# A change to a kernel

A Trainium2 kernel in Tile for eight cores. Each change is traced through the code before it is run; then its result is given, and at the end why.

## The inputs

From the reference program:

~~~python
kernel_name = 'mk_seq_preln_d1_jaxref_r4_bbb792'
~~~

The reference program's inputs, by name, type and shape, before any split over the cores:

~~~text
L0_attn_x: bfloat16 [1, 2048, 512]
L0_attn_ln1_g: bfloat16 [512]
L0_attn_ln1_b: bfloat16 [512]
L0_attn_ln2_g: bfloat16 [512]
L0_attn_ln2_b: bfloat16 [512]
L0_attn_tm_decay: bfloat16 [512]
L0_attn_tm_first: bfloat16 [512]
L0_attn_tm_mk: bfloat16 [1, 1, 512]
L0_attn_tm_mv: bfloat16 [1, 1, 512]
L0_attn_tm_mr: bfloat16 [1, 1, 512]
L0_attn_Wk: bfloat16 [512, 512]
L0_attn_Wv: bfloat16 [512, 512]
L0_attn_Wr: bfloat16 [512, 512]
L0_attn_Wo: bfloat16 [512, 512]
L0_attn_cm_mk: bfloat16 [1, 1, 512]
L0_attn_cm_mr: bfloat16 [1, 1, 512]
L0_attn_Wkey: bfloat16 [2048, 512]
L0_attn_Wval: bfloat16 [512, 2048]
L0_attn_Wcr: bfloat16 [512, 512]
L0_ffn_w_gate_up: bfloat16 [4096, 512]
L0_ffn_w_down: bfloat16 [512, 2048]
~~~

## The kernel

This version passes the check below. Parts that the changes do not touch are left out, as marked.

~~~python
import numpy as np
import concourse.bass as bass
from concourse import mybir
from concourse.libnrt import PhysicalAddress, get_dma_mask_from_physical, logical_to_physical_core_id
from concourse.masks import make_identity
DT = mybir.dt.bfloat16
F32 = mybir.dt.float32
ALU = mybir.AluOpType
ACTF = mybir.ActivationFunctionType
EPS = 1e-5
G8 = [list(range(8))]
def input_shard_spec():
# ... lines 13 to 17 left out
def kernel(tc, ins, outs):
# ... lines 19 to 28 left out
    ):
        ident = cp.tile([128, 128], DT, name="ident")
        make_identity(nc, ident[:])
        def psum(name, shape=(128, 512), dt=F32):
            return pp.tile(list(shape), dt, name=name, tag="ps")
        mask_d = nc.inline_tensor(
            np.concatenate([np.zeros((1, 128)), np.ones((7, 128))]).astype(np.float32), name="mask_c"
        )
        c8 = np.zeros((8, 28), np.float32)
        for k in range(4):
            c8[0:4, k] = c8[4:8, 4 + k] = 1.0 / 512
            c8[k, 8 + 2 * k : 10 + 2 * k] = 1, 0
            c8[4 + k, 8 + 2 * k : 10 + 2 * k] = 0, 1
            c8[k, 16 + 2 * k : 18 + 2 * k] = -1, 0
            c8[4 + k, 16 + 2 * k : 18 + 2 * k] = 1, -1
            c8[4 + k, 24 + k] = 1
        c8_d = nc.inline_tensor(c8, name="c8_c")
        misc = pm.tile([128, 512], F32, name="misc")
        xh = ap.tile([8, 128], DT, name="xh")
        xt = [ap.tile([128, 512], DT, name=f"x{h}") for h in range(2)]
        names = [["ln1_g", "ln1_b", "tm_mr", "tm_mv"], ["ln2_g", "ln2_b", "cm_mk", "cm_mr"]]
        prm = [[cp.tile([128, 128], DT, name=f"prm{s}{i}") for i in range(4)] for s in range(2)]
        for s, i in ((0, 0), (0, 1), (0, 2), (0, 3), (1, 0), (1, 1), (1, 2), (1, 3)):
            nc.vector.memset(prm[s][i][:], 0.0)
        def load_param(eng, s, i):
            v = ins["L0_attn_" + names[s][i]]
            v = v[:] if len(v.shape) == 1 else v[0, 0, :]
            eng.dma_start(out=prm[s][i][0:4, :], in_=v.rearrange("(c p) -> c p", p=128))
        def wt(name, src, rows, cols):
            t = wp.tile([128, cols // 128, rows], DT, name=name)
            nc.sync.dma_start_transpose(out=t[:], in_=src)
            return t
        wr = [wt("wr0", ins["L0_attn_Wr"][0:256, :], 256, 512)]
        nc.scalar.preload_act_table_set("silu_and_others")
        h8 = cp.tile([8, 28], F32, name="h8")
        nc.gpsimd.dma_start(out=h8[:], in_=c8_d[:, :])
        load_param(nc.sync, 0, 0)
        load_param(nc.sync, 0, 2)
        load_param(nc.gpsimd, 0, 3)
        pid = nc.scalar.partition_id()
        nc.scalar.dma_start(out=xt[0][:], in_=x[0, bass.ds(pid * 256, 128), :])
        nc.scalar.dma_start(
            out=xh[:], in_=x[0, bass.ds(((pid + 7) & 7) * 256 + 254, 2), :].rearrange("r (k p) -> (r k) p", k=4)
        )
        nc.scalar.dma_start(out=xt[1][:], in_=x[0, bass.ds(pid * 256 + 128, 128), :])
        load_param(nc.scalar, 1, 0)
        mask = cp.tile([128, 1], F32, name="mask")
        nc.gpsimd.dma_start(
            out=mask[:], in_=mask_d[bass.ds(nc.gpsimd.partition_id(), 1), :].rearrange("a p -> p a")
        )
        load_param(nc.gpsimd, 0, 1)
        load_param(nc.gpsimd, 1, 1)
        load_param(nc.gpsimd, 1, 3)
        nhalf = cp.tile([128, 1], F32, name="nhalf")
        nc.vector.memset(nhalf[:], -0.5)
        avg = cp.tile([128, 128], F32, name="avg")
        nc.vector.memset(avg[:], 1.0 / 512)
        def warm_up(n):
# ... lines 87 to 93 stand in the diff
        wcr = wt("wcr", ins["L0_attn_Wcr"][:, :], 512, 512)
        wval = [wt(f"wval{j}", ins["L0_attn_Wval"][:, 1024 * j : 1024 * j + 1024], 512, 1024) for j in range(2)]
        wg, wu = [], []
        for j in range(2):
            wg.append(wt(f"wg{j}", ins["L0_ffn_w_gate_up"][1024 * j : 1024 * j + 1024, :], 1024, 512))
            wu.append(wt(f"wu{j}", ins["L0_ffn_w_gate_up"][2048 + 1024 * j : 2048 + 1024 * j + 1024, :], 1024, 512))
        wd = [wt(f"wd{j}", ins["L0_ffn_w_down"][:, 1024 * j : 1024 * j + 1024], 512, 1024) for j in range(2)]
        ET = mybir.EngineType
        with tc.manual_schedule(engines={ET.PE, ET.DVE, ET.Activation, ET.Pool}):
            par, parm, mixb = [None] * 2, [None] * 2, [[None] * 2 for _ in range(2)]
            def params(s):
                pps = misc[:, 128 + 16 * s : 144 + 16 * s]
                for i in range(4):
                    c = 128 + 16 * s + 4 * i
                    nc.tensor.matmul(misc[:, c : c + 4], prm[s][i][:], ident[:, 0:4], start=True, stop=True)
                return pps
            def keep_params(s, pps):
                par[s] = cp.tile([128, 16], F32, name=f"par{s}")
                nc.scalar.copy(par[s][:], pps)
            ohm = cp.tile([128, 4, 130], DT, name="ohm")
            sel8 = cp.tile([128, 2, 4], DT, name="sel8")
            turner = cp.tile([128, 258], DT, name="turner")
            def spreads():
                nc.vector.tensor_copy(turner[:, 2:130], ident[:])
                nc.vector.memset(turner[:, 0:2], 0.0)
                nc.vector.tensor_tensor(turner[:, 130:258], ident[:], turner[:, 1:129], ALU.subtract)
            def spread(s, i, nm):
                ps = psum(nm)
                for k in range(4):
                    nc.tensor.matmul(
                        ps[:, 128 * k : 128 * k + 128],
                        ident[:, k : k + 1].to_broadcast([128, 128]),
                        prm[s][i][:],
                        start=True,
                        stop=True,
                    )
                return ps
            def keep(ps, nm):
                t = cp.tile([128, 512], DT, name=nm)
                nc.scalar.copy(t[:], ps[:])
                return t
            def mix_weights(s, i):
                mixb[s][i] = cp.tile([128, 4, 128], DT, name=f"mixb{s}{i}")
                nc.gpsimd.tensor_copy(
                    mixb[s][i][:], par[s][:, 8 + 4 * i : 12 + 4 * i].unsqueeze(2).to_broadcast([128, 4, 128])
                )
            def masked_params(s):
                parm[s] = cp.tile([128, 8], F32, name=f"parm{s}")
                nc.vector.tensor_scalar(parm[s][:], par[s][:, 0:8], mask[:], None, ALU.mult)
            def aggregate(st, n, nm):
                mv = kp.tile([128, 2], F32, name=f"mv{nm}")
                nc.vector.bn_aggr(mv[:n], st[:n].rearrange("p a b -> p (a b)"))
                return mv
            def moments(srcs, n, nm):
                st = kp.tile([128, len(srcs), 6], F32, name=f"st{nm}")
                for i, src in enumerate(srcs):
                    nc.vector.bn_stats(st[:n, i, :], src)
                return aggregate(st, n, nm)
            def stats(srcs, n, e, nm):
                return finish_stats(moments(srcs, n, nm), n, e, nm)
            def finish_stats(mv, n, e, nm):
                ve = kp.tile([128, 1], F32, name=f"ve{nm}")
                rs = kp.tile([128, 1], F32, name=f"rs{nm}")
                nc.vector.tensor_scalar(ve[:n], mv[:n, 1:2], e, None, ALU.add)
                nc.gpsimd.tensor_tensor(rs[:n], ve[:n], nhalf[:n], ALU.pow)
                return mv, rs
            def first_scale(var, n, nm, of=1.0):
                ve = kp.tile([128, 1], F32, name=f"ve{nm}")
                rs = [kp.tile([128, 1], F32, name=f"rs{nm}{i}") for i in range(2)]
                nc.vector.tensor_scalar(ve[:n], var, (1.0 + EPS) * of, EPS * EPS, ALU.mult, ALU.add)
                nc.gpsimd.tensor_tensor(rs[0][:n], ve[:n], nhalf[:n], ALU.pow)
                return rs
            def second_variance(var, n, nm, of=1.0):
                ve = kp.tile([128, 1], F32, name=f"vf{nm}")
                nc.vector.tensor_scalar(ve[:n], var, 0.25 * of, 0.25 * EPS, ALU.mult, ALU.add)
                return ve
            def neg_mean(mv, rs, n, i, nm):
                t = kp.tile([128, 1], F32, name=f"nm{nm}")
                nc.vector.scalar_tensor_tensor(t[:n], mv[:n, 0:1], -1.0, rs[i][:n], ALU.mult, ALU.mult)
                return t
            def affine(dst, src, n, nmr, rs, i):
                nc.scalar.activation(dst, src, ACTF.Identity, bias=nmr[:n], scale=rs[i][:n])
            def normed(src, n, mv, rs, nm):
                z = kp.tile([128, 512], DT, name=f"z{nm}")
                nc.vector.tensor_scalar(z[:n], src, mv[:n, 0:1], rs[:n], ALU.subtract, ALU.mult)
                return z
            def flip(z):
                zps = [psum("zp", (128, 2, 128), DT) for _ in range(2)]
                for k in range(4):
                    nc.tensor.transpose(zps[k // 2][:, k % 2, :], z[:, 128 * k : 128 * k + 128], ident[:])
                return zps
            def turn_gain(zt, c0, xg, dt):
                for k in range(4):
                    nc.tensor.matmul(
                        zt[k // 2][:, k % 2, 0 : c0 + 129],
                        xg[:, 128 * k : 128 * k + 128],
                        dt[:, 1 - c0 : 130],
                        start=k % 2 == 0,
                        stop=False,
                    )
            def turn_bias(zt, c0, s, rows):
                for k in range(4):
                    nc.tensor.matmul(
                        zt[k // 2][:, k % 2, 0 : c0 + 129],
                        prm[s][1][:],
                        rows(k),
                        start=False,
                        stop=False,
                    )
            def turn_mix(zt, c0, xm, dt, last=False):
                for k in range(4):
                    nc.tensor.matmul(
                        zt[k // 2][:, k % 2, c0 : c0 + 128],
                        xm[:, 128 * k : 128 * k + 128],
                        dt[:, 130:258],
                        start=False,
                        stop=last and k % 2 == 1,
                    )
            def scaled_turner(rs, nm):
                dt = kp.tile([128, 258], DT, name=f"dt{nm}")
                nc.vector.tensor_scalar(dt[:], turner[:], rs[:], None, ALU.mult)
                return dt
            def centred(dst, src, mv, gain):
                nc.vector.scalar_tensor_tensor(dst[:], src, mv[:, 0:1], gain[:], ALU.subtract, ALU.mult)
            def two_banks(nm):
                return [psum(nm, (128, 2, 256)) for _ in range(2)]
            def put(dst, c0, zps, s, between=()):
                if s is None:
                    nc.vector.tensor_copy(dst[:, 0:2, c0 : c0 + 128], zps[0][:])
                    nc.scalar.copy(dst[:, 2:4, c0 : c0 + 128], zps[1][:])
                    return
                p = par[s]
                todo = list(between)
                for k in (0, 2, 1, 3):
                    d, zk, g, b = dst[:, k, c0 : c0 + 128], zps[k // 2][:, k % 2, :], p[:, k : k + 1], p[:, 4 + k : 5 + k]
                    if k < 2:
                        nc.vector.tensor_scalar(d, zk, g, b, ALU.mult, ALU.add)
                        if todo:
                            todo.pop(0)()
                    else:
                        nc.scalar.activation(d, zk, ACTF.Identity, bias=b, scale=g)
            def cols(t, s, j, n):
                return t[s][:, 4 * j : 4 * j + 4].unsqueeze(2).to_broadcast([128, 4, n])
            def diff(d, h, n):
                nc.vector.tensor_tensor(d[:, :, 0:n], h[:, :, 1 : n + 1], h[:, :, 0:n], ALU.subtract)
            def mix(dst, h, d, mb, between=None):
                t = kp.tile([128, 4, 128], DT, name="mixt")
                nc.vector.tensor_tensor(t[:], d[:], mb[:], ALU.mult)
                if between:
                    between()
                nc.vector.tensor_tensor(dst[:], t[:], h[:, :, 0:128], ALU.add)
            hT = ap.tile([128, 4, 129], DT, name="hT")
            dT = ap.tile([128, 4, 128], DT, name="dT")
            mrA = ap.tile([128, 4, 130], DT, name="mrA")
            mvA = ap.tile([128, 4, 129], DT, name="mvA")
            mrB = ap.tile([128, 4, 128], DT, name="mrB")
            mvB = ap.tile([128, 4, 128], DT, name="mvB")
            rvT = ap.tile([128, 4, 257], DT, name="rvT")
            x0 = [ap.tile([128, 512], DT, name=f"x0_{h}") for h in range(2)]
            h2T = ap.tile([128, 4, 129], DT, name="h2T")
            d2T = ap.tile([128, 4, 128], DT, name="d2T")
            mkh = [ap.tile([128, 4, 129 - h], DT, name=f"mk{h}") for h in range(2)]
# ... lines 256 to 266 stand in the diff
                            w[b // 2][:, k, 128 * (b % 2) : 128 * (b % 2) + 128]
                            if type(w) is list
                            else w[:, k, 128 * b : 128 * b + 128],
                            m[:, k, 0:n],
                            start=k == 0,
                            stop=k == 3,
                        )
                return pss
            def gate_r(rps, n, q):
                th = kp.tile([128, 2, 129], DT, name=f"th{q}")
                nc.scalar.activation(th[:, :, 0:n], rps[q][:, :, 0:n], ACTF.Tanh, scale=0.5)
                return [th]
            def gated(ths, vps, c0, n, qs=(0, 1)):
                for q in qs:
                    nc.vector.scalar_tensor_tensor(
                        rvT[:, 2 * q : 2 * q + 2, c0 : c0 + n], ths[q][:, :, 0:n], 1.0, vps[q][:, :, 0:n], ALU.add, ALU.mult
                    )
            def out_proj(h):
                c0 = 1 + 128 * h
                ops = [psum("op", (128, 256)) for _ in range(2)]
                for i in range(2):
                    f = slice(256 * i, 256 * i + 256)
                    nc.tensor.matmul(ops[i][:], ident[:], x0[h][:, f], start=True, stop=False)
                    for k in range(4):
                        nc.tensor.matmul(ops[i][:], rvT[:, k, c0 : c0 + 128], wo[:, k, f], start=False, stop=k == 3)
                return ops
            def ln2_moments(h, ops, st, i):
                nc.vector.bn_stats(st[:, i, :], ops[i][:])
                nc.scalar.copy(x2[h][:, 256 * i : 256 * i + 256], ops[i][:])
            warm_up(20)
            spreads()
            nc.vector.tensor_copy(sel8[:], ident[:, 0:4].unsqueeze(1).to_broadcast([128, 2, 4]))
            nc.vector.tensor_copy(ohm[:], ident[:, 0:4].unsqueeze(2).to_broadcast([128, 4, 130]))
            m0 = moments([xt[0][:]], 128, "a0")
            r0 = first_scale(m0[:, 1:2], 128, "a0")
            junk = kp.tile([8, 128], F32, name="junk")
            tot = kp.tile([8, 1], F32, name="tot")
            neg = kp.tile([8, 1], F32, name="neg")
# ... lines 305 to 310 stand in the diff
            ve0 = second_variance(m0[:, 1:2], 128, "a0")
# ... lines 312 to 323 stand in the diff
                nc.tensor.matmul(
                    p8[0:8, 128 * i : 128 * i + 128],
                    sel8[:].rearrange("p h k -> p (h k)"),
                    prm[0][r][:],
                    start=True,
# ... lines 329 to 355 stand in the diff
                    nc.tensor.matmul(z[:, 0:2], a8[:], de[:, 2 * k : 2 * k + 2], start=False, stop=False)
                    nc.tensor.matmul(z[:, 0:2], b8[i][:], de[:, 8 + 2 * k : 10 + 2 * k], start=False, stop=k % 2 == 1)
            def corrections(zt, i):
                for k in range(4):
# ... lines 360 to 422 stand in the diff
            for b in range(4):
                for k in range(4):
                    nc.tensor.matmul(
                        misc[:, 164 + b : 165 + b],
                        wo[:, k, 128 * b : 128 * b + 128],
                        rvT[:, k, 0:1],
                        start=False,
                        stop=b == 3 and k == 3,
                    )
            x2h = kp.tile([128, 4], F32, name="x2h")
            sumh = kp.tile([128, 1], F32, name="sumh")
            meanh, varh = misc[:, 168:169], misc[:, 169:170]
            dh = kp.tile([128, 4], F32, name="dh")
# ... lines 436 to 505 stand in the diff
                                kps[:, 128 * b4 : 128 * b4 + 128],
                                wkey[j][:, k, 128 * b : 128 * b + 128],
                                mkh[h][:, k, 0:128],
                                start=k == 0,
                                stop=k == 3,
                            )
                    bb = 8 * j + 4 * q
                    nc.scalar.activation(
                        kkT[:, bb : bb + 4, 128 * h : 128 * h + 128], kps[:].rearrange("p (b t) -> p b t", b=4), ACTF.Silu
                    )
            def recept(h):
                cps = psum("cps")
                for k in range(4):
                    nc.tensor.matmul(cps[:], mch[h][:, k, :], wcr[:, k, :], start=k == 0, stop=k == 3)
                nc.scalar.activation(thc[h][:], cps[:], ACTF.Tanh, scale=0.5)
            y = [ap.tile([128, 512], F32, name=f"y{h}") for h in range(2)]
            z3T = ap.tile([128, 4, 256], DT, name="z3T")
            def value(h, between=None):
                vps = psum("vps")
                for k in range(16):
                    if k == 13 and between:
                        between()
                    nc.tensor.matmul(
                        vps[:], kkT[:, k, 128 * h : 128 * h + 128], wval[k // 8][:, k % 8, :], start=k == 0, stop=k == 15
                    )
                return vps
            def ln3(h, vps):
                sk = kp.tile([128, 512], F32, name="sk")
                nc.vector.scalar_tensor_tensor(sk[:], thc[h][:], 1.0, vps[:], ALU.add, ALU.mult)
# ... lines 535 to 542 stand in the diff
            mix(mch[1], h2T, d2T, mixb[1][1])
            for h in range(2):
                nc.vector.scalar_tensor_tensor(xx2[h][:], x2[h][:], 0.5, xt[h][:], ALU.mult, ALU.add)
            key(1, 0)
            key(1, 1)
            vA = value(0)
            recept(1)
            zA = ln3(0, vA)
            vB = value(1, lambda: put(z3T, 0, flip(zA), None))
            zB = ln3(1, vB)
            aT = ap.tile([128, 16, 256], DT, name="aT")
            def gated_up(h, j):
                for q in range(2):
                    gps = psum("gps")
                    ups = psum("ups")
                    for ps, w in ((gps, wg[j]), (ups, wu[j])):
                        for b4 in range(4):
                            b = 4 * q + b4
                            for k in range(4):
                                nc.tensor.matmul(
                                    ps[:, 128 * b4 : 128 * b4 + 128],
                                    w[:, k, 128 * b : 128 * b + 128],
                                    z3T[:, k, 128 * h : 128 * h + 128],
                                    start=k == 0,
                                    stop=k == 3,
                                )
                    sg = kp.tile([128, 512], DT, name="sg")
                    nc.scalar.activation(sg[:], gps[:], ACTF.Silu)
                    bb = 8 * j + 4 * q
                    nc.vector.tensor_tensor(
                        aT[:, bb : bb + 4, 128 * h : 128 * h + 128],
                        sg[:].rearrange("p (b t) -> p b t", b=4),
                        ups[:].rearrange("p (b t) -> p b t", b=4),
                        ALU.mult,
                    )
            pieces = [(0, 0, 512), (1, 0, 256), (1, 256, 256)]
            ov = out[0, :, :].rearrange("(r h p) f -> h p r f", r=8, h=2)
            every = [ap.tile([128, 8, n], DT, name=f"every{i}") for i, (h, c, n) in enumerate(pieces)]
            def down(h, c, n):
                dps = psum("dps")
                for k in range(16):
                    nc.tensor.matmul(
                        dps[:, 0:n],
                        aT[:, k, 128 * h : 128 * h + 128],
                        wd[k // 8][:, k % 8, c : c + n],
                        start=k == 0,
                        stop=k == 15,
                    )
                res = ap.tile([128, n], DT, name=f"res{h}{c}")
                nc.vector.tensor_tensor(res[:], dps[:, 0:n], y[h][:, c : c + n], ALU.add)
                return res
            gated_up(0, 0)
            zps = flip(zB)
            put(z3T, 128, zps, None)
# ... lines 597 to 621 left out
~~~

## The check

Each version is built for the chip and then run in the instruction-level simulator with its race detector on. The run must end, and the outputs must be finite and agree with the reference within bounds. A version can fail by a data race, a semaphore race, a deadlock, NaN or inf, wrong values, a read of memory that it has not written, or a refusal by the build. The simulator fills memory that was never written with NaN and refuses most reads of bytes that still belong to an earlier tile. Tile gives a tile its slot at its first write; tiles of one tag take their slots in the order in which the code first writes them, while other ready work may be reordered; a deadlock over slots is found when the kernel is built. The race detector takes semaphore waits and drains, with what follows from them, as order. Queue order serves between TensorE's matmuls and transposes, except in the row-tile case below; on another engine it does not order a compute instruction's write after an earlier compute instruction's read, whatever the distance. It also counts as data races, when nothing orders them, two engines on one PSUM bank and 32-partition quadrant, reads included; two matmuls from different row tiles of one tiling mode into one bank and quadrant; and two Pool instructions in which different Q7 cores both read or both write the same 16 partitions, the cores being counted from each operand's start partition. A wait on an engine's compute instruction covers its earlier compute instructions. Most reads of SBUF or PSUM bytes last written under another tensor's name are refused, padding included.

## Change 1, to the kernel above

~~~diff
--- before.py
+++ after.py
@@ -87,7 +87,6 @@
             for i in range(n):
                 nc.tensor.matmul(misc[:, 0:128], ident[:], ident[:], start=True, stop=True)
         wr.append(wt("wr1", ins["L0_attn_Wr"][256:512, :], 256, 512))
-        load_param(nc.scalar, 1, 2)
         wv = wt("wv", ins["L0_attn_Wv"][:, :], 512, 512)
         wo = wt("wo", ins["L0_attn_Wo"][:, :], 512, 512)
         wkey = [wt(f"wkey{j}", ins["L0_attn_Wkey"][1024 * j : 1024 * j + 1024, :], 1024, 512) for j in range(2)]
@@ -256,11 +255,11 @@
             mch = [ap.tile([128, 4, 128], DT, name=f"mc{h}") for h in range(2)]
             x2 = [ap.tile([128, 512], F32, name=f"x2_{h}") for h in range(2)]
             xx2 = [ap.tile([128, 512], F32, name=f"xx2_{h}") for h in range(2)]
-            def proj(w, m, n, nm, between=None):
+            def proj(w, m, n, nm, between={}):
                 pss = [psum(nm, (128, 2, 256)) for _ in range(2)]
                 for b in range(4):
-                    if b == 2 and between:
-                        between()
+                    if b in between:
+                        between[b]()
                     for k in range(4):
                         nc.tensor.matmul(
                             pss[b // 2][:, b % 2, 0:n],
@@ -305,6 +304,7 @@
             ssq = kp.tile([8, 1], F32, name="ssq")
             m8, v8 = misc[0:8, 160:161], misc[0:8, 161:162]
             nc.scalar.activation(junk[:], xh[:], ACTF.Identity, accum_out=tot[:])
+            load_param(nc.scalar, 1, 2)
             g_ps = spread(0, 0, "g_ps")
             nc.tensor.matmul(m8, h8[:, 0:8], tot[:], start=True, stop=True)
             nc.vector.tensor_scalar(neg[:], m8, -1.0, None, ALU.mult)
@@ -312,12 +312,6 @@
             mr_ps = spread(0, 2, "mr_ps")
             nc.scalar.activation(junk[:], xh[:], ACTF.Square, bias=neg[:], accum_out=ssq[:])
             mr_bc = keep(mr_ps, "mr_bc")
-            rb = [kp.tile([128, 128], DT, name=f"rb{i}") for i in range(2)]
-            cr = kp.tile([128, 4], DT, name="cr")
-            inv = kp.tile([128, 1], F32, name="inv")
-            nc.gpsimd.tensor_tensor(ohm[:, :, 1], ohm[:, :, 1], mask[:].to_broadcast([128, 4]), ALU.mult)
-            nc.gpsimd.tensor_scalar(inv[:], mask[:], -1.0, 1.0, ALU.mult, ALU.add)
-            nc.gpsimd.tensor_tensor(cr[:], ident[:, 0:4], inv[:].to_broadcast([128, 4]), ALU.mult)
             mv_ps = spread(0, 3, "mv_ps")
             p8 = psum("p8")
             for i, r in enumerate((0, 2, 3)):
@@ -329,27 +323,38 @@
                     stop=True,
                 )
             nc.tensor.matmul(v8, h8[:, 0:8], ssq[:], start=True, stop=True)
-            pps0 = params(0)
-            warm_up(6)
             xg = ap.tile([128, 512], DT, name="xg")
             xm = [ap.tile([128, 512], DT, name=f"xm{i}") for i in range(2)]
             centred(xg, xt[0][:], m0, g_ps)
             dt0 = scaled_turner(r0[0], "0")
+            veh = kp.tile([8, 1], F32, name="veh")
+            rh = kp.tile([8, 1], F32, name="rh")
+            vh2 = kp.tile([8, 1], F32, name="vh2")
+            rh2 = kp.tile([8, 1], F32, name="rh2")
+            nc.vector.tensor_scalar(veh[:], v8, 1.0 + EPS, EPS * EPS, ALU.mult, ALU.add)
             a8 = kp.tile([8, 128], DT, name="a8")
             b8 = [kp.tile([8, 128], DT, name=f"b8{i}") for i in range(2)]
             nc.vector.scalar_tensor_tensor(a8[:], xh[:], neg[:], p8[0:8, 0:128], ALU.add, ALU.mult)
-            veh = kp.tile([8, 1], F32, name="veh")
-            rh = kp.tile([8, 1], F32, name="rh")
-            nc.vector.tensor_scalar(veh[:], v8, 1.0 + EPS, EPS * EPS, ALU.mult, ALU.add)
+            nc.vector.tensor_scalar(vh2[:], v8, 0.25, 0.25 * EPS, ALU.mult, ALU.add)
+            rb = [kp.tile([128, 128], DT, name=f"rb{i}") for i in range(2)]
+            cr = kp.tile([128, 4], DT, name="cr")
+            inv = kp.tile([128, 1], F32, name="inv")
+            nc.gpsimd.tensor_tensor(ohm[:, :, 1], ohm[:, :, 1], mask[:].to_broadcast([128, 4]), ALU.mult)
             nc.gpsimd.tensor_tensor(rh[:], veh[:], nhalf[:8], ALU.pow)
+            nc.gpsimd.tensor_scalar(inv[:], mask[:], -1.0, 1.0, ALU.mult, ALU.add)
+            nc.gpsimd.tensor_tensor(cr[:], ident[:, 0:4], inv[:].to_broadcast([128, 4]), ALU.mult)
+            nc.gpsimd.tensor_tensor(r0[1][:], ve0[:], nhalf[:], ALU.pow)
+            nc.gpsimd.tensor_tensor(rh2[:], vh2[:], nhalf[:8], ALU.pow)
+            zr, zv = two_banks("zr"), two_banks("zv")
+            turn_gain(zr, 1, xg, dt0)
+            turn_gain(zv, 1, xg, dt0)
+            pps0 = params(0)
             nc.vector.tensor_tensor(xm[0][:], xg[:], mr_bc[:], ALU.mult)
             mv_bc = keep(mv_ps, "mv_bc")
             keep_params(0, pps0)
-            for i in range(2):
-                nc.gpsimd.tensor_tensor(rb[i][:], prm[0][1][:], prm[0][2 + i][:], ALU.mult)
-            nc.gpsimd.tensor_tensor(r0[1][:], ve0[:], nhalf[:], ALU.pow)
+            mix_weights(0, 0)
+            mix_weights(0, 1)
             de = kp.tile([8, 16], DT, name="de")
-            zr, zv = two_banks("zr"), two_banks("zv")
             def edges(zt, i):
                 for k in range(4):
                     z = zt[k // 2][:, k % 2, :]
@@ -360,63 +365,53 @@
                     nc.tensor.matmul(
                         zt[k // 2][:, k % 2, 1:2], rb[i][:], cr[:, k : k + 1], start=False, stop=False
                     )
-            turn_gain(zr, 1, xg, dt0)
             turn_mix(zr, 1, xm[0], dt0)
+            for i in range(2):
+                nc.vector.tensor_tensor(b8[i][:], a8[:], p8[0:8, 128 + 128 * i : 256 + 128 * i], ALU.mult)
+            nc.vector.tensor_scalar(de[:], h8[:, 8:24], rh[:], mask[:8], ALU.mult, ALU.mult)
+            for i in range(2):
+                nc.vector.tensor_tensor(rb[i][:], prm[0][1][:], prm[0][2 + i][:], ALU.mult)
             turn_bias(zr, 1, 0, lambda k: ohm[:, k, :])
-            nc.vector.tensor_tensor(b8[0][:], a8[:], p8[0:8, 128:256], ALU.mult)
-            nc.vector.tensor_scalar(de[:], h8[:, 8:24], rh[:], mask[:8], ALU.mult, ALU.mult)
+            turn_bias(zv, 1, 0, lambda k: ohm[:, k, :])
             corrections(zr, 0)
             edges(zr, 0)
-            turn_gain(zv, 1, xg, dt0)
-            turn_bias(zv, 1, 0, lambda k: ohm[:, k, :])
             corrections(zv, 1)
             nc.vector.tensor_tensor(xm[1][:], xg[:], mv_bc[:], ALU.mult)
+            turn_mix(zv, 1, xm[1], dt0)
+            edges(zv, 1)
+            nc.vector.tensor_copy(mrA[:, 0:2, :], zr[0][:, :, 0:130])
+            nc.scalar.copy(mrA[:, 2:4, :], zr[1][:, :, 0:130])
+            nc.vector.tensor_copy(mvA[:, 0:2, :], zv[0][:, :, 0:129])
+            nc.scalar.copy(mvA[:, 2:4, :], zv[1][:, :, 0:129])
             st1 = kp.tile([128, 1, 6], F32, name="sta1")
             nc.vector.bn_stats(st1[:, 0, :], xt[1][:])
-            nc.vector.tensor_copy(mrA[:, 0:2, :], zr[0][:, :, 0:130])
-            nc.scalar.copy(mrA[:, 2:4, :], zr[1][:, :, 0:130])
-            nc.vector.tensor_tensor(b8[1][:], a8[:], p8[0:8, 256:384], ALU.mult)
-            turn_mix(zv, 1, xm[1], dt0)
-            edges(zv, 1)
             rps0 = proj(wr, mrA, 129, "rp")
-            nc.vector.tensor_copy(mvA[:, 0:2, :], zv[0][:, :, 0:129])
-            nc.scalar.copy(mvA[:, 2:4, :], zv[1][:, :, 0:129])
+            nm0 = neg_mean(m0, r0, 128, 1, "0")
+            nmh = kp.tile([8, 1], F32, name="nmh")
+            nc.vector.tensor_tensor(nmh[:], neg[:], rh2[:], ALU.mult)
             m1 = aggregate(st1, 128, "a1")
             r1 = first_scale(m1[:, 1:2], 128, "a1")
-            nm0 = neg_mean(m0, r0, 128, 1, "0")
-            affine(x0[0][:], xt[0][:], 128, nm0, r0, 1)
-            vh2 = kp.tile([8, 1], F32, name="vh2")
-            rh2 = kp.tile([8, 1], F32, name="rh2")
-            nc.vector.tensor_scalar(vh2[:], v8, 0.25, 0.25 * EPS, ALU.mult, ALU.add)
             ve1 = second_variance(m1[:, 1:2], 128, "a1")
-            z = normed(xt[1][:], 128, m1, r1[0], "b")
-            nc.gpsimd.tensor_tensor(rh2[:], vh2[:], nhalf[:8], ALU.pow)
-            mix_weights(0, 0)
+            nc.gpsimd.tensor_tensor(r1[1][:], ve1[:], nhalf[:], ALU.pow)
             nc.gpsimd.tensor_copy(hT[:, :, 0], mrA[:, :, 129])
-            nc.gpsimd.tensor_tensor(r1[1][:], ve1[:], nhalf[:], ALU.pow)
-            mix_weights(0, 1)
             sel1 = cp.tile([8, 4], DT, name="sel1")
             nc.gpsimd.tensor_copy(sel1[:], h8[:, 24:28])
-            zps = flip(z)
-            nmh = kp.tile([8, 1], F32, name="nmh")
-            nc.vector.tensor_tensor(nmh[:], neg[:], rh2[:], ALU.mult)
+            affine(x0[0][:], xt[0][:], 128, nm0, r0, 1)
+            vps0 = proj(wv, mvA, 129, "vp")
             ths0 = gate_r(rps0, 129, 0) + gate_r(rps0, 129, 1)
             x0h = kp.tile([8, 128], DT, name="x0h")
             nc.scalar.activation(x0h[:], xh[:], ACTF.Identity, bias=nmh[:], scale=rh2[:])
-            vps0 = proj(wv, mvA, 129, "vp")
+            gated(ths0, vps0, 0, 129, (0,))
+            z = normed(xt[1][:], 128, m1, r1[0], "b")
+            gated(ths0, vps0, 0, 129, (1,))
+            zps = flip(z)
+            g2_ps = spread(1, 0, "g2_ps")
             mk_ps = spread(1, 2, "mk_ps")
-            mc_ps = spread(1, 3, "mc_ps")
-            g2_ps = spread(1, 0, "g2_ps")
             pps1 = params(1)
             put(hT, 1, zps, 0)
-            diff(dT, hT, 128)
-            gated(ths0, vps0, 0, 129)
-            nm1 = neg_mean(m1, r1, 128, 1, "1")
+            g2_bc = keep(g2_ps, "g2_bc")
             keep_params(1, pps1)
-            g2_bc = keep(g2_ps, "g2_bc")
             mk_bc = keep(mk_ps, "mr_bc")
-            affine(x0[1][:], xt[1][:], 128, nm1, r1, 1)
-            mix(mrB, hT, dT, mixb[0][0])
             opA = out_proj(0)
             ohp = misc[:, 164:168]
             nc.tensor.matmul(ohp, x0h[:], sel1[:], start=True, stop=False)
@@ -436,70 +431,103 @@
             sqh = kp.tile([128, 4], F32, name="sqh")
             ssh = kp.tile([128, 1], F32, name="ssh")
             stA = kp.tile([128, 2, 6], F32, name="stb0")
-            mix(mvB, hT, dT, mixb[0][1], lambda: ln2_moments(0, opA, stA, 0))
+            nm1 = neg_mean(m1, r1, 128, 1, "1")
+            ln2_moments(0, opA, stA, 0)
+            diff(dT, hT, 128)
+            masked_params(1)
+            mix(mrB, hT, dT, mixb[0][0], lambda: ln2_moments(0, opA, stA, 1))
             nc.vector.tensor_scalar(x2h[:], ohp, 1.0, 0.0, ALU.mult, ALU.add, accum_out=sumh[:])
-            ln2_moments(0, opA, stA, 1)
-            masked_params(1)
-            mc_bc = keep(mc_ps, "mv_bc")
             mA = aggregate(stA, 128, "b0")
-            rps1 = proj(wr, mrB, 128, "rp", lambda: nc.tensor.matmul(meanh, avg[:], sumh[:], start=True, stop=True))
             mA, rA = finish_stats(mA, 128, 4 * EPS, "b0")
-            om = kp.tile([128, 2, 4], F32, name="om")
+            def halo_variance():
+                nc.vector.tensor_scalar(dh[:], x2h[:], meanh, None, ALU.subtract)
+                nc.vector.scalar_tensor_tensor(sqh[:], dh[:], 1.0, dh[:], ALU.mult, ALU.mult, accum_out=ssh[:])
+                nc.tensor.matmul(varh, avg[:], ssh[:], start=True, stop=True)
+            rps1 = proj(
+                wr,
+                mrB,
+                128,
+                "rp",
+                {
+                    1: lambda: nc.tensor.matmul(meanh, avg[:], sumh[:], start=True, stop=True),
+                    3: halo_variance,
+                },
+            )
+            om = kp.tile([128, 4], F32, name="om")
+            dm = kp.tile([128, 4], F32, name="dm")
             nb = kp.tile([128, 4], F32, name="nb")
-            nc.gpsimd.tensor_scalar(om[:], par[1][:, 8:16].rearrange("p (i k) -> p i k", i=2), -1.0, 1.0, ALU.mult, ALU.add)
+            nc.gpsimd.tensor_scalar(om[:], par[1][:, 8:12], -1.0, 1.0, ALU.mult, ALU.add)
+            nc.gpsimd.tensor_tensor(dm[:], par[1][:, 12:16], par[1][:, 8:12], ALU.subtract)
             nc.gpsimd.tensor_tensor(nb[:], parm[1][:, 4:8], par[1][:, 4:8], ALU.subtract)
+            affine(x0[1][:], xt[1][:], 128, nm1, r1, 1)
             xg2 = ap.tile([128, 512], DT, name="xg")
-            xm2 = [ap.tile([128, 512], DT, name=f"xm{i}") for i in range(2)]
-            nc.vector.tensor_scalar(dh[:], x2h[:], meanh, None, ALU.subtract)
-            nc.vector.scalar_tensor_tensor(sqh[:], dh[:], 1.0, dh[:], ALU.mult, ALU.mult, accum_out=ssh[:])
-            ths1 = gate_r(rps1, 128, 0) + gate_r(rps1, 128, 1)
+            xm2 = ap.tile([128, 512], DT, name="xm0")
+            dg = kp.tile([128, 4], F32, name="dg")
+            vareh = kp.tile([128, 1], F32, name="vareh")
+            rsh = kp.tile([128, 1], F32, name="rsh")
+            eh = kp.tile([128, 2, 4], F32, name="eh")
+            centred(xg2, x2[0][:], mA, g2_bc)
+            dt2 = scaled_turner(rA, "2")
+            zk = two_banks("zk")
+            turn_gain(zk, 0, xg2, dt2)
+            turn_bias(zk, 0, 1, lambda k: ident[:, k : k + 1].to_broadcast([128, 129]))
+            nc.vector.tensor_tensor(xm2[:], xg2[:], mk_bc[:], ALU.mult)
+            turn_mix(zk, 0, xm2, dt2, True)
+            nc.vector.tensor_scalar(vareh[:], varh, 4 * EPS, None, ALU.add)
+            nc.vector.tensor_tensor(dg[:], dh[:], parm[1][:, 0:4], ALU.mult)
+            nc.gpsimd.tensor_tensor(rsh[:], vareh[:], nhalf[:], ALU.pow)
+            nc.gpsimd.tensor_tensor(sqh[:], dg[:], rsh[:].to_broadcast([128, 4]), ALU.mult)
+            nc.gpsimd.tensor_tensor(sqh[:], sqh[:], nb[:], ALU.add)
+            nc.gpsimd.tensor_tensor(eh[:, 0, :], om[:], sqh[:], ALU.mult)
+            nc.gpsimd.tensor_tensor(eh[:, 1, :], dm[:], sqh[:], ALU.mult)
             mix_weights(1, 0)
             mix_weights(1, 1)
-            zk = two_banks("zk")
-            vps1 = proj(wv, mvB, 128, "vp", lambda: nc.tensor.matmul(varh, avg[:], ssh[:], start=True, stop=True))
-            vareh = kp.tile([128, 1], F32, name="vareh")
-            rsh = kp.tile([128, 1], F32, name="rsh")
-            centred(xg2, x2[0][:], mA, g2_bc)
-            dt2 = scaled_turner(rA, "2")
-            turn_gain(zk, 0, xg2, dt2)
-            nc.vector.tensor_tensor(xm2[0][:], xg2[:], mk_bc[:], ALU.mult)
-            turn_bias(zk, 0, 1, lambda k: ident[:, k : k + 1].to_broadcast([128, 129]))
-            turn_mix(zk, 0, xm2[0], dt2, True)
-            dg = kp.tile([128, 4], F32, name="dg")
-            nc.vector.tensor_tensor(dg[:], dh[:], parm[1][:, 0:4], ALU.mult)
-            nc.vector.tensor_scalar(vareh[:], varh, 4 * EPS, None, ALU.add)
-            nc.gpsimd.tensor_tensor(rsh[:], vareh[:], nhalf[:], ALU.pow)
-            eh = kp.tile([128, 2, 4], F32, name="eh")
-            nc.gpsimd.tensor_tensor(sqh[:], dg[:], rsh[:].to_broadcast([128, 4]), ALU.mult)
-            nc.gpsimd.tensor_tensor(sqh[:], sqh[:], nb[:], ALU.add)
-            nc.gpsimd.tensor_tensor(eh[:], om[:], sqh[:].unsqueeze(1).to_broadcast([128, 2, 4]), ALU.mult)
+            ths1 = gate_r(rps1, 128, 0) + gate_r(rps1, 128, 1)
+            mix(mvB, hT, dT, mixb[0][1])
+            vps1 = proj(wv, mvB, 128, "vp")
+            nc.vector.tensor_copy(mkh[0][:, 0:2, :], zk[0][:, :, 0:129])
+            nc.scalar.copy(mkh[0][:, 2:4, :], zk[1][:, :, 0:129])
+            nc.vector.tensor_tensor(mkh[0][:, :, 0], mkh[0][:, :, 0], eh[:, 0, :], ALU.add)
+            nc.gpsimd.tensor_copy(h2T[:, :, 0], mkh[0][:, :, 128])
             gated(ths1, vps1, 129, 128)
-            opB = out_proj(1)
-            def evacuate(dst, zt, i, n):
-                nc.vector.tensor_copy(dst[:, 0:2, 0:n], zt[0][:, :, 0:n])
-                nc.scalar.copy(dst[:, 2:4, 0:n], zt[1][:, :, 0:n])
-                nc.vector.tensor_tensor(dst[:, :, 0], dst[:, :, 0], eh[:, i, :], ALU.add)
-            evacuate(mkh[0], zk, 0, 129)
-            nc.gpsimd.tensor_copy(h2T[:, :, 0], mkh[0][:, :, 128])
-            nc.vector.tensor_tensor(xm2[1][:], xg2[:], mc_bc[:], ALU.mult)
-            zc = two_banks("zc")
-            turn_gain(zc, 0, xg2, dt2)
-            turn_bias(zc, 0, 1, lambda k: ident[:, k : k + 1].to_broadcast([128, 129]))
-            turn_mix(zc, 0, xm2[1], dt2, True)
             stB = kp.tile([128, 2, 6], F32, name="stb1")
-            for i in range(2):
-                ln2_moments(1, opB, stB, i)
-            mB, rB = finish_stats(aggregate(stB, 128, "b1"), 128, 4 * EPS, "b1")
-            evacuate(mch[0], zc, 1, 128)
-            zB = normed(x2[1][:], 128, mB, rB, "b")
+            box = []
+            def second_half():
+                opB = out_proj(1)
+                zd = two_banks("zd")
+                for k in range(4):
+                    nc.tensor.matmul(
+                        zd[k // 2][:, k % 2, 0:128],
+                        xg2[:, 128 * k : 128 * k + 128],
+                        dt2[:, 130:258],
+                        start=k % 2 == 0,
+                        stop=k % 2 == 1,
+                    )
+                for i in range(2):
+                    ln2_moments(1, opB, stB, i)
+                mB, rB = finish_stats(aggregate(stB, 128, "b1"), 128, 4 * EPS, "b1")
+                def recept_input(ks):
+                    for k in ks:
+                        nc.vector.scalar_tensor_tensor(
+                            mch[0][:, k, :],
+                            zd[k // 2][:, k % 2, 0:128],
+                            dm[:, k : k + 1],
+                            mkh[0][:, k, 0:128],
+                            ALU.mult,
+                            ALU.add,
+                        )
+                recept_input((0, 1, 2))
+                box.append(normed(x2[1][:], 128, mB, rB, "b"))
+                recept_input((3,))
+                nc.vector.tensor_tensor(mch[0][:, :, 0], mch[0][:, :, 0], eh[:, 1, :], ALU.subtract)
             kkT = ap.tile([128, 16, 256], DT, name="kkT")
             thc = [ap.tile([128, 512], F32, name=f"thc{h}") for h in range(2)]
-            def key(h, j, between=None):
+            def key(h, j, between={}):
                 for q in range(2):
                     kps = psum("kps")
                     for b4 in range(4):
-                        if between and (q, b4) == (0, 1):
-                            between()
+                        if (q, b4) in between:
+                            between[q, b4]()
                         b = 4 * q + b4
                         for k in range(4):
                             nc.tensor.matmul(
@@ -535,8 +563,8 @@
                 nc.vector.scalar_tensor_tensor(y[h][:], sk[:], 0.5, xx2[h][:], ALU.mult, ALU.add)
                 mv, rs = stats([y[h][:]], 128, EPS, "c%d" % h)
                 return normed(y[h][:], 128, mv, rs, "c")
-            key(0, 0)
-            key(0, 1, lambda: put(h2T, 1, flip(zB), 1))
+            key(0, 0, {(1, 0): second_half})
+            key(0, 1, {(1, 1): lambda: put(h2T, 1, flip(box[0]), 1)})
             diff(d2T, h2T, 128)
             mix(mkh[1], h2T, d2T, mixb[1][0])
             recept(0)
~~~

### Trace

1. Hunks, in order.
 - `load_param(nc.scalar, 1, 2)` leaves the prologue and returns inside the manual schedule, after the `tot` activation.
 - `proj` and `key` take a dict of callbacks.
 - `rb`, `cr`, `inv` and the mask product on `ohm` move later; `rb` moves from Pool to DVE; `warm_up(6)` goes.
 - `zr` and `zv` (tag "ps") are first written before `params(0)`; `rh2` and `r0[1]` move up.
 - `mc_ps`, `mc_bc`, `zc` and the second `xm2` go. `varh` moves into `proj` b == 3. `om` becomes [128,4]; `dm` is new.
 - `second_half` runs inside `key(0,0)` and writes `opB` and `zd`; `mch[0]` is built from `zd`, `dm` and `mkh[0]`.

2. Moved DMA. Is prm[1][2] loaded before it is read? Its memset is in the DVE prologue, and the DMA overwrites rows 0:4. Readers are `spread(1, 2, "mk_ps")` and `params(1)`, both traced far below, so Tile's tracked dependencies put the memset before the DMA and the DMA before them. It is a plain copy on the ACT queue, not a transpose, so the corruption of two transpose streams does not arise.

3. PSUM slots, first half. `misc` takes one bank; the buffer count of `pp` is left out, at most 7 given eight banks. First writes: g_ps, mr_ps, mv_ps, p8, zr0, zr1, zv0, zv1. Eight tiles before `keep(mv_ps)`: can PE stick at zv1? g_ps is freed by `centred(xg, ...)` on DVE and mr_ps by `keep(mr_ps, "mr_bc")` on ACT. Both are issued earlier and need nothing from zv. The rest is p8, mv_ps, zr x2, zv x2 = 6 live. Seven slots suffice, and six would too.

4. Later slots. rp (2) needs mrA, which frees zr. vp (2) needs mvA, which frees zv. zp (2) needs z, then g2_ps and mk_ps. With rp 2 + vp 2 + zp 2 + g2 = 7, mk_ps needs one back: `gate_r` on ACT and `gated` on DVE are issued earlier and wait on nothing after it. opA needs rvT, so vp is gone. rps1 follows the opA evacuations. zk 2 + rps1 2 + vps1 2 = 6, and `gate_r(rps1...)` is issued before vps1. No circular wait there.

5. Slots in `second_half`. At q = 1 the tile() call for kps precedes the callback, but the slot comes with the first write, after it. Live: kps of q = 0 (its Silu is already issued), opB 2, zd 2, then kps: 6. opB is freed by `ln2_moments` and zd by `recept_input`, all issued inside the callback. In `key(0,1)` at (1,1) `box[0]` exists, as key(0,0) ran first; two zp tiles fit beside kps.

6. Accumulation bits. zr and zv interleave, but each lies in its own two banks. `turn_gain` starts at k = 0 and k = 2; by the Trainium skill's PSUM page that clears the whole bank's bits, so k = 1 and 3 overwrite and later passes add. zv's order is now gain, bias, corrections, mix, edges; sums commute, and `edges` carries the closing stop. zd: start at k even, stop at k odd, columns 0:128 of each half; reads are the same columns.

7. `misc`. The group in `ohp` opens with start=True and closes in the loop of 16 right after, with no start between them on PE. `meanh` at b == 1 starts after it closes and clears only bits. `x2h` reads ohp before, and meanh needs `sumh` from it. v8 readers `veh` and `vh2` are issued before `params(0)` writes the bank; Tile serializes two engines on one bank of one tensor.

8. Does `halo_variance` stall? PE at b == 3 waits for `ssh` on DVE, which waits for meanh from b == 1, earlier on PE. DVE ahead of `dh` holds `mix(mrB...)`, `x2h`, aggregate and `ve`; none needs a later PE instruction. rA's pow on Pool needs only `ve`. It terminates.

9. First reads of moved names. `de` needs rh (Pool, issued before) and precedes `edges`. `b8[0]` and `b8[1]` follow a8 and precede `edges`. rb on DVE precedes `corrections(zr, 0)`; cr and the masked ohm come from Pool before `turn_bias`. `x0h` needs nmh and rh2, both issued. `nm1` needs r1[1], issued on Pool before. `affine(x0[1]...)` precedes `out_proj(1)`. `mixb[0]` needs par[0], kept one line above. `masked_params(1)` follows `keep_params(1, pps1)`. All close.

10. Reused names. mk_bc takes "mr_bc", whose last reader is xm[0]; xg2 takes "xg", last read by the zr/zv gains and xm[1]; xm2 takes "xm0", last read by `turn_mix(zr...)`. All readers precede. xg2 and dt2 stay live to zd: no other tile takes "xg" or "dt2" in the printed lines.

11. Is the new `mch[0]` arithmetic right? The turner's columns 130:258 are e_j minus e_(j-1), scaled by rA, so zd_j = h_j - h_(j-1) for j >= 1. mkh_j = h_(j-1) + mk(h_j - h_(j-1)); adding (mr - mk) zd_j gives the cm_mr mix. `dm` is par[1][:,12:16] - par[1][:,8:12], which is cm_mr - cm_mk. Good for j = 1 and j = 127.

12. Column 0. zk_0 = b + mk·g·xn_0. sqh = mask·h_(-1) - b through nb. eh0 = (1-mk)·sqh makes mkh_0 exact. zd_0 = g·xn_0, with no bias. mkh_0 + dm·zd_0 lacks -(mr-mk)(h_(-1) - b) = -dm·sqh; the code subtracts `eh[:, 1, :]` = dm·sqh. Exact. mkh column 0 already holds eh0 when `recept_input` reads it, as the line sits earlier on DVE. Column 128 = h_127 feeds `h2T[:, :, 0]`.

13. Operands. `recept_input`: one PSUM input (zd), an fp32 [128,1] scalar, bf16 SBUF in1, one quadrant. Pool touches only SBUF: om, dm, nb, sqh, eh. Its operands start at partition 0, so each core stays on its own partitions. rb on DVE has two SBUF inputs from partition 0.

14. In-place `mch[0][:, :, 0]` follows DVE writes of the same tile, and `mkh[0][:, :, 0]` also follows an ACT write of 2:4; Tile tracks both. `recept(0)` reads mch[0] well below. For `mkh[0]` the removed `evacuate` took nothing else: mkh copies and the eh addition are rewritten inline.

15. Weighing. No fault was found. The riskiest new places are the slot order with zr and zv opened early, closed by `centred(xg, xt[0][:], m0, g_ps)`, and mch[0] read from zd, closed by the column-0 subtraction of `eh[:, 1, :]`. What remains is the unprinted pool sizes. The version is expected to pass.

Verdict before the run: it passes the check (chance of passing: 83 in 100).

### Result

The version passed the check.

## Why change 1 passed

A near version read memory that it had not written, or went out of bounds:

~~~text
concourse.bass_interp.WorkerFailure: Worker process crashed during simulation: 1 (exit code 1), 2 (exit code 1), 3 (exit code 1), 4 (exit code 1), 5 (exit code 1), 6 (exit code 1), 7 (exit code 1), 8 (exit code 1)
Worker 1 raised RuntimeError: Attempt to read data for sbuf tensor ssh_512 (id: 110) accessed memory that's uninitialized
(The other workers' errors are in this exception's `raised`, and on stderr.)
~~~

From that version to this one:

~~~diff
--- before.py
+++ after.py
@@ -440,4 +440,8 @@
             mA = aggregate(stA, 128, "b0")
             mA, rA = finish_stats(mA, 128, 4 * EPS, "b0")
+            def halo_variance():
+                nc.vector.tensor_scalar(dh[:], x2h[:], meanh, None, ALU.subtract)
+                nc.vector.scalar_tensor_tensor(sqh[:], dh[:], 1.0, dh[:], ALU.mult, ALU.mult, accum_out=ssh[:])
+                nc.tensor.matmul(varh, avg[:], ssh[:], start=True, stop=True)
             rps1 = proj(
                 wr,
@@ -447,5 +451,5 @@
                 {
                     1: lambda: nc.tensor.matmul(meanh, avg[:], sumh[:], start=True, stop=True),
-                    3: lambda: nc.tensor.matmul(varh, avg[:], ssh[:], start=True, stop=True),
+                    3: halo_variance,
                 },
             )
@@ -463,7 +467,5 @@
             rsh = kp.tile([128, 1], F32, name="rsh")
             eh = kp.tile([128, 2, 4], F32, name="eh")
-            nc.vector.tensor_scalar(dh[:], x2h[:], meanh, None, ALU.subtract)
             centred(xg2, x2[0][:], mA, g2_bc)
-            nc.vector.scalar_tensor_tensor(sqh[:], dh[:], 1.0, dh[:], ALU.mult, ALU.mult, accum_out=ssh[:])
             dt2 = scaled_turner(rA, "2")
             zk = two_banks("zk")
~~~

The place most easily broken was the halo variance. `nc.tensor.matmul(varh, avg[:], ssh[:], start=True, stop=True)` now sits in the middle of `proj`, and its operand comes from two DVE instructions that depend on the earlier `meanh` matmul. Tile derives dependencies from the order in which the code writes the accesses, so the `accum_out=ssh[:]` instruction must be written before that matmul.

`halo_variance` keeps this right. It issues `dh`, then the `accum_out=ssh[:]` instruction, then the matmul, all at b == 3. `meanh` was issued at b == 1, so nothing waits on a later PE instruction.

The near version had only the matmul at 3. Both DVE lines stood after `proj`, beside `centred(xg2, ...)`. The matmul therefore came before any write of `ssh`, and no wait could attach to it. Its message names exactly that tensor: `ssh_512` "accessed memory that's uninitialized". The rule is the checker's refusal of unwritten memory, shown in the message. What the chip would compute from the stale bytes was not run.

The trace in hindsight. Step 8 decided it. It follows `meanh` to `dh` to `ssh` to `varh`, though it asks only about a stall; step 9's list of first reads leaves `ssh` out, and step 15 ranks other places as riskiest.

Step 4 is false in "opA needs rvT, so vp is gone". Each `ops[i]` is first written by `ident` times `x0[h]`, which needs no `rvT`, so the slot of `ops[0]` is taken without it. The conclusion stands, because the `gated` calls that free vp are issued earlier.

Steps 3 to 5 rest on the left-out size of `pp`. The pass settles that the slots suffice. Step 12's column 0 algebra recounts correctly.

To carry over. When a matmul is moved into a callback inside another loop, check that the instructions writing its operand are written before it in the code; here `ssh` had to move with `varh`.
